# A change to a kernel

A Trainium2 kernel in Tile for eight cores. Each change is traced through the code before it is run; then its result is given, and at the end why.

## The inputs

From the reference program:

~~~python
kernel_name = 'mk_seq_preln_d1_jaxref_r4_bbcf32'
~~~

The reference program's inputs, by name, type and shape, before any split over the cores:

~~~text
L0_attn_x: bfloat16 [2, 2048, 512]
L0_attn_wq_w: bfloat16 [512, 512]
L0_attn_wq_b: bfloat16 [512]
L0_attn_wk_w: bfloat16 [512, 512]
L0_attn_wk_b: bfloat16 [512]
L0_attn_wkl_w: bfloat16 [512, 128]
L0_attn_wkl_b: bfloat16 [128]
L0_attn_wv_w: bfloat16 [512, 512]
L0_attn_wv_b: bfloat16 [512]
L0_attn_wvl_w: bfloat16 [512, 128]
L0_attn_wvl_b: bfloat16 [128]
L0_attn_upk_w: bfloat16 [16, 128, 32]
L0_attn_upk_b: bfloat16 [16, 32]
L0_attn_upv_w: bfloat16 [16, 128, 32]
L0_attn_upv_b: bfloat16 [16, 32]
L0_attn_wo_w: bfloat16 [512, 512]
L0_attn_wo_b: bfloat16 [512]
L0_ffn_gate_w: bfloat16 [8, 512]
L0_ffn_w_gate: bfloat16 [8, 512, 352]
L0_ffn_w_up: bfloat16 [8, 512, 352]
L0_ffn_w_down: bfloat16 [8, 352, 512]
L0_ffn_sw_gate: bfloat16 [512, 352]
L0_ffn_sw_up: bfloat16 [512, 352]
L0_ffn_sw_down: bfloat16 [352, 512]
~~~

## The kernel

This version passes the check below. Lines that stand in the diff are not repeated here, as marked.

~~~python
import concourse.bass as bass
import concourse.tile as tile
from concourse import mybir
from concourse.kernels.custom_comms.mesh import (
    tile_mesh_allgather_device,
    tile_mesh_alltoall_device,
)
F32 = mybir.dt.float32
F16 = mybir.dt.float16
BF16 = mybir.dt.bfloat16
ACT = mybir.ActivationFunctionType
ALU = mybir.AluOpType
AX = mybir.AxisListType
GROUPS = [list(range(8))]
NEG = -3.0e38
MASKV = -1.0e30
def input_shard_spec():
    hd = ("core_b", "hbm")
    return {
        "L0_attn_wq_w": (None, hd),
        "L0_attn_wq_b": (hd,),
        "L0_attn_upk_w": (hd, None, None),
        "L0_attn_upv_w": (hd, None, None),
        "L0_attn_upv_b": (hd, None),
    }
def kernel(tc, ins, outs):
    nc = tc.nc
    out = outs[0]
    A = lambda n: ins["L0_attn_" + n]
    Fi = lambda n: ins["L0_ffn_" + n]
# ... lines 31 to 36 stand in the diff
    with contextlib.ExitStack() as es:
# ... lines 38 to 72 stand in the diff
        for dc in range(4):
            nc.sync.dma_start(out=gw[:, dc, :], in_=Fi("gate_w")[:, dc * 128:(dc + 1) * 128].rearrange("e p -> p e"))
        xres = big.tile([128, 4, D], BF16, name="xres")
        for b in range(2):
            for j in range(4):
                nc.sync.dma_start(out=xres[64 * b:64 * b + 64, j, :],
                                  in_=xflat[bass.ds(pid * 64 + b * S + j * 512, 64), :])
        wob = cst.tile([128, D], BF16, name="wob")
        nc.sync.dma_start(out=wob[:], in_=A("wo_b")[:].unsqueeze(0).to_broadcast([128, D]))
        wg = big.tile([128, 4, NF], BF16, name="wg")
        wu = big.tile([128, 4, NF], BF16, name="wu")
        wd = big.tile([128, NCH, D], BF16, name="wd")
        for (t, rn, sn) in ((wg, "w_gate", "sw_gate"), (wu, "w_up", "sw_up")):
            for dc in range(4):
                nc.sync.dma_start(out=t[:, dc, 0:2816].rearrange("p (e f) -> p e f", e=8),
                                  in_=Fi(rn)[:, dc * 128:(dc + 1) * 128, :].rearrange("e p f -> p e f"))
            nc.sync.dma_start(out=t[:, :, 2816:3168], in_=Fi(sn)[:, :].rearrange("(c p) f -> p c f", p=128))
        nc.sync.dma_start(out=wd[:, 0:22, :],
                          in_=Fi("w_down")[:, :, :].rearrange("e f d -> (e f) d").rearrange("(c p) d -> p c d", p=128))
# ... lines 92 to 275 stand in the diff
            nc.gpsimd.tensor_tensor(out=xbs[j // 2][:, j % 2, :], in0=xres[:, j, :], in1=wob[:], op=ALU.add)
        for j in range(4):
            px = ps1.tile([128, 512], F32, name="px", tag="p1")
            av = at[j][:].rearrange("p (b g) t -> p g b t", b=2)
            for g in range(4):
# ... lines 281 to 296 stand in the diff
            nc.vector.max(out=v8[:], in_=lg[:])
            msk = wk_pool.tile([128, 8], F32, name="msk")
            nc.vector.tensor_scalar(msk[:], lg[:], v8[:, 1:2], None, op0=ALU.is_ge)
            nv = wk_pool.tile([128, 1], F32, name="nv")
            nc.vector.tensor_scalar(nv[:], v8[:, 0:1], -1.0, None, op0=ALU.mult)
            ex = wk_pool.tile([128, 8], F32, name="ex")
            nc.scalar.activation(ex[:], lg[:], ACT.Exp, bias=nv[:], scale=1.0)
            em = wk_pool.tile([128, 8], F32, name="em")
            sm = wk_pool.tile([128, 1], F32, name="sm")
            nc.vector.tensor_tensor(out=em[:], in0=ex[:], in1=msk[:], op=ALU.mult)
            nc.vector.tensor_reduce(out=sm[:], in_=em[:], axis=AX.X, op=ALU.add)
            rsm = wk_pool.tile([128, 1], F32, name="rsm")
            nc.vector.reciprocal(rsm[:], sm[:])
            gt = wk_pool.tile([128, 128], F16, name="gt")
            nc.gpsimd.memset(gt[:], 0.0)
            nc.vector.tensor_scalar(gt[:, 0:8], em[:], rsm[:], None, op0=ALU.mult)
            nc.vector.memset(gt[:, 8:9], 1.0)
            pg = ps1.tile([128, 128], F16, name="pg", tag="p1")
# ... lines 315 to 322 stand in the diff
            cs = slice(c * 128, c * 128 + m)
# ... lines 324 to 330 stand in the diff
                G = ps1.tile([128, 512], F32, name="G", tag="p1")
                nc.tensor.matmul(G[:m, :], lhsT=sel[:, cs], rhs=gT[:], start=True, stop=True)
                tt = wk_pool.tile([128, 512], F16, name="tt")
                nc.vector.tensor_tensor(out=tt[:m, :], in0=gu[:m, 1, :], in1=sg[:m, :], op=ALU.mult)
                nc.vector.tensor_tensor(out=hc(c)[0][:m, hc(c)[1], :], in0=G[:m, :], in1=tt[:m, :], op=ALU.mult)
# ... lines 336 to 347 stand in the diff
                tile_mesh_allgather_device(tc, ev[:], yo[:, fs], "R p f -> S p R f", replica_groups=GROUPS)
                for b in range(2):
                    nc.sync.dma_start(out=out[b, j * 512:(j + 1) * 512, fs].rearrange("(r t) d -> t r d", t=64),
                                      in_=ev[64 * b:64 * b + 64, :, :])
~~~

## The check

Each version is built for the chip and then run in the instruction-level simulator with its race detector on. The run must end, and the outputs must be finite and agree with the reference within bounds. A version can fail by a data race, a semaphore race, a deadlock, NaN or inf, wrong values, a read of memory that it has not written, or a refusal by the build. The simulator fills memory that was never written with NaN and refuses most reads of bytes that still belong to an earlier tile. Tile gives a tile its slot at its first write; tiles of one tag take their slots in the order in which the code first writes them, while other ready work may be reordered; a deadlock over slots is found when the kernel is built. The race detector takes semaphore waits and drains, with what follows from them, as order. Queue order serves between TensorE's matmuls and transposes, except in the row-tile case below; on another engine it does not order a compute instruction's write after an earlier compute instruction's read, whatever the distance. It also counts as data races, when nothing orders them, two engines on one PSUM bank and 32-partition quadrant, reads included; two matmuls from different row tiles of one tiling mode into one bank and quadrant; and two Pool instructions in which different Q7 cores both read or both write the same 16 partitions, the cores being counted from each operand's start partition. A wait on an engine's compute instruction covers its earlier compute instructions. Most reads of SBUF or PSUM bytes last written under another tensor's name are refused, padding included.

## Change 1, to the kernel above

~~~diff
--- before.py
+++ after.py
@@ -31,6 +31,7 @@
     x = A("x")
     S, D, NF = 2048, 512, 3168
     NCH = 25
+    SC = 32.0 ** -0.5
     pid = nc.partition_id()
     xflat = x[:, :, :].rearrange("b s d -> (b s) d")
     import contextlib
@@ -38,35 +39,44 @@
         cst = es.enter_context(tc.sbuf_pool(name="cst", bufs=1))
         wk_pool = es.enter_context(tc.sbuf_pool(name="wk", bufs=2))
         big = es.enter_context(tc.sbuf_pool(name="big", bufs=1))
-        ppool = es.enter_context(tc.sbuf_pool(name="pp", bufs=2))
-        ps1 = es.enter_context(tc.psum_pool(name="ps1", bufs=2))
+        ppool = es.enter_context(tc.sbuf_pool(name="pp", bufs=4))
+        ps1 = es.enter_context(tc.psum_pool(name="ps1", bufs=3))
         ps2 = es.enter_context(tc.psum_pool(name="ps2", bufs=2))
         psO = es.enter_context(tc.psum_pool(name="psO", bufs=1))
-        xt = big.tile([128, 16, D], BF16, name="xt")
-        for c in range(4):
-            src = xflat[bass.ds((pid // 4) * S + c * 512, 512), :]
-            eng = nc.sync if c % 2 == 0 else nc.scalar
-            eng.dma_start(out=xt[:, 4 * c:4 * c + 4, :], in_=src.rearrange("(t p) d -> p t d", p=128))
-        wq = cst.tile([128, 4, 128], BF16, name="wq")
-        nc.scalar.dma_start(out=wq[:], in_=A("wq_w")[:, :].rearrange("(c p) o -> p c o", p=128))
-        bq = cst.tile([128, 1], BF16, name="bq")
-        nc.scalar.dma_start(out=bq[:], in_=A("wq_b")[:].unsqueeze(1))
         wlat = {}
         for n in ("k", "v"):
             wT = big.tile([128, 4, D], BF16, name="w%sT" % n, tag="ev", bufs=4)
             wn = big.tile([128, 4, D], BF16, name="w%sn" % n, tag="ev", bufs=4)
-            nc.sync.dma_start(out=wn[:], in_=A("w%s_w" % n)[:, :].rearrange("(c p) o -> p c o", p=128))
             wl = cst.tile([128, 4, 128], BF16, name="w%sl" % n)
-            nc.scalar.dma_start(out=wl[:], in_=A("w%sl_w" % n)[:, :].rearrange("(c p) o -> p c o", p=128))
             up = cst.tile([128, 4, 32], BF16, name="up%s" % n)
-            nc.scalar.dma_start(out=up[:], in_=A("up%s_w" % n)[:, :, :].rearrange("h l e -> l h e"))
             wlat[n] = (wn, wT, wl, up)
+        xt = big.tile([128, 16, D], BF16, name="xt")
+        wq = cst.tile([128, 4, 128], BF16, name="wq")
+        bq = cst.tile([128, 2], BF16, name="bq")
         bv = cst.tile([128, 4], BF16, name="bv")
-        nc.scalar.dma_start(out=bv[:], in_=A("wv_b")[:].rearrange("(c p) -> p c", p=128))
         bvl = cst.tile([128, 1], BF16, name="bvl")
-        nc.scalar.dma_start(out=bvl[:], in_=A("wvl_b")[:].unsqueeze(1))
         upvb = cst.tile([128, 1], BF16, name="upvb")
-        nc.scalar.dma_start(out=upvb[:], in_=A("upv_b")[:, :].rearrange("h e -> (h e)").unsqueeze(1))
+        def xload(eng, c):
+            src = xflat[bass.ds((pid // 4) * S + c * 512, 512), :]
+            eng.dma_start(out=xt[:, 4 * c:4 * c + 4, :], in_=src.rearrange("(t p) d -> p t d", p=128))
+        nc.sync.dma_start(out=wlat["k"][0][:], in_=A("wk_w")[:, :].rearrange("(c p) o -> p c o", p=128))
+        nc.scalar.dma_start(out=wlat["k"][2][:], in_=A("wkl_w")[:, :].rearrange("(c p) o -> p c o", p=128))
+        nc.scalar.dma_start(out=wlat["k"][3][:], in_=A("upk_w")[:, :, :].rearrange("h l e -> l h e"))
+        nc.gpsimd.memset(bq[:], 0.0)
+        xload(nc.sync, 0)
+        nc.scalar.dma_start(out=wq[:], in_=A("wq_w")[:, :].rearrange("(c p) o -> p c o", p=128))
+        nc.scalar.dma_start(out=wlat["v"][0][:], in_=A("wv_w")[:, :].rearrange("(c p) o -> p c o", p=128))
+        xload(nc.sync, 1)
+        for s in range(2):
+            nc.scalar.dma_start(out=bq[64 * s:64 * s + 32, :],
+                                in_=A("wq_b")[:].rearrange("(pr s e) -> s e pr", s=2, e=32)[s])
+        nc.scalar.dma_start(out=wlat["v"][2][:], in_=A("wvl_w")[:, :].rearrange("(c p) o -> p c o", p=128))
+        nc.scalar.dma_start(out=wlat["v"][3][:], in_=A("upv_w")[:, :, :].rearrange("h l e -> l h e"))
+        xload(nc.sync, 2)
+        xload(nc.sync, 3)
+        nc.sync.dma_start(out=bv[:], in_=A("wv_b")[:].rearrange("(c p) -> p c", p=128))
+        nc.sync.dma_start(out=bvl[:], in_=A("wvl_b")[:].unsqueeze(1))
+        nc.sync.dma_start(out=upvb[:], in_=A("upv_b")[:, :].rearrange("h e -> (h e)").unsqueeze(1))
         wo = cst.tile([128, 4, D], BF16, name="wo")
         nc.sync.dma_start(out=wo[:], in_=A("wo_w")[:, :].rearrange("(c p) o -> p c o", p=128))
         gw = cst.tile([128, 4, 8], BF16, name="gw")
@@ -92,184 +102,311 @@
         nc.sync.dma_start(out=wd[:, 22:24, :], in_=Fi("sw_down")[0:256, :].rearrange("(c p) d -> p c d", p=128))
         nc.sync.dma_start(out=wd[0:96, 24, :], in_=Fi("sw_down")[256:352, :])
         ident = cst.tile([128, 128], F16, name="ident")
+        identb = cst.tile([128, 128], BF16, name="identb")
         nc.gpsimd.memset(ident[:], 1.0)
         nc.gpsimd.affine_select(out=ident[:], in_=ident[:], pattern=[[1, 128]], base=0, channel_multiplier=-1,
                                 compare_op=ALU.is_equal, fill=0.0)
-        identb = cst.tile([128, 128], BF16, name="identb")
         nc.gpsimd.tensor_copy(out=identb[:], in_=ident[:])
         ones = cst.tile([128, 32], BF16, name="ones")
         nc.gpsimd.memset(ones[:], 1.0)
-        orow = cst.tile([128, 128], BF16, name="orow")
-        nc.gpsimd.memset(orow[:], 0.0)
-        for h in range(4):
-            nc.vector.memset(orow[32 * h:32 * h + 1, :], 1.0)
-        mask = cst.tile([128, 512], F32, name="mask")
-        nc.gpsimd.memset(mask[:], 0.0)
-        nc.gpsimd.affine_select(out=mask[:, 384:512], in_=mask[:, 384:512], pattern=[[-1, 128]], base=0,
-                                channel_multiplier=1, compare_op=ALU.is_ge, fill=MASKV)
-        mE = cst.tile([128, 4, 128], BF16, name="mE")
-        mM = cst.tile([128, 4, 128], BF16, name="mM")
-        nc.gpsimd.memset(mE[:], 0.0)
-        nc.gpsimd.memset(mM[:], 0.0)
-        for h in range(4):
-            hs = slice(32 * h, 32 * h + 32)
-            nc.gpsimd.affine_select(out=mE[hs], in_=mE[hs], pattern=[[-32, 4], [1, 128]], base=0, channel_multiplier=-1,
+        mhalf = cst.tile([128, 4], F32, name="mhalf")
+        nc.gpsimd.memset(mhalf[:], -0.5)
+        arow = cst.tile([128, 1], F32, name="arow")
+        nc.gpsimd.memset(arow[:], 0.0)
+        for s in range(2):
+            nc.gpsimd.memset(arow[64 * s + 32:64 * s + 33, :], 1.0)
+        mE = cst.tile([128, 2, 128], BF16, name="mE")
+        m1 = cst.tile([128, 2, 128], BF16, name="m1")
+        m2 = cst.tile([128, 2, 128], BF16, name="m2")
+        for t in (mE, m1, m2):
+            nc.gpsimd.memset(t[:], 0.0)
+        for s in range(2):
+            hs = slice(64 * s, 64 * s + 64)
+            nc.gpsimd.affine_select(out=mE[hs], in_=mE[hs], pattern=[[-64, 2], [1, 128]], base=0, channel_multiplier=-1,
                                     compare_op=ALU.not_equal, fill=1.0)
-            nc.gpsimd.affine_select(out=mM[hs], in_=mM[hs], pattern=[[-32, 4], [1, 128]], base=0, channel_multiplier=-1,
+            nc.gpsimd.affine_select(out=m2[hs], in_=m2[hs], pattern=[[-64, 2], [1, 128]], base=0, channel_multiplier=-1,
                                     compare_op=ALU.is_ge, fill=MASKV)
-        negm = []
-        for t in range(4):
-            nm = cst.tile([128, 128], BF16, name="negm%d" % t)
+            nc.gpsimd.affine_select(out=m1[hs], in_=m1[hs], pattern=[[64, 2], [-1, 128]], base=0, channel_multiplier=1,
+                                    compare_op=ALU.is_ge, fill=MASKV)
+        ngm = []
+        for t in range(2):
+            nm = cst.tile([128, 2, 2, 128], F16, name="ngm%d" % t)
             nc.gpsimd.memset(nm[:], 0.0)
-            negm.append(nm)
+            ngm.append(nm)
+        wqp = cst.tile([128, 4, 2, 128], BF16, name="wqp")
+        nc.gpsimd.memset(wqp[:], 0.0)
+        wkp = cst.tile([128, 4, 2, 128], F16, name="wkp")
+        nc.gpsimd.memset(wkp[:], 0.0)
+        wvo = cst.tile([128, 4, 128], F16, name="wvo")
+        Vx = big.tile([128, 16, 128], F16, name="V")
+        strips = lambda t: t[:].rearrange("p c r (s e) -> p (c r s) e", s=2)[:, :, 0:32]
+        nc.gpsimd.tensor_copy(out=strips(wqp), in_=wq[:].rearrange("p c (h e) -> p (c h) e", e=32))
+        bqf = cst.tile([128, 2], F32, name="bqf")
+        nc.gpsimd.tensor_scalar(bqf[:], bq[:], SC, None, op0=ALU.mult)
+        sel = cst.tile([128, NF], F16, name="sel")
+        tieb = cst.tile([128, 8], F32, name="tieb")
         eps = cst.tile([128, 1], F32, name="eps")
-        nc.gpsimd.memset(eps[:], 1e-5)
-        sel = cst.tile([128, NF], F16, name="sel")
-        nc.gpsimd.memset(sel[:], 1.0)
-        nc.gpsimd.affine_select(out=sel[:], in_=sel[:], pattern=[[1, NF]], base=0, channel_multiplier=-352,
-                                compare_op=ALU.is_ge, fill=0.0)
-        nc.gpsimd.affine_select(out=sel[:], in_=sel[:], pattern=[[-1, NF]], base=351, channel_multiplier=352,
-                                compare_op=ALU.is_ge, fill=0.0)
-        tieb = cst.tile([128, 8], F32, name="tieb")
-        nc.gpsimd.iota(tieb[:], pattern=[[1, 8]], base=0, channel_multiplier=0, allow_small_or_imprecise_dtypes=True)
-        nc.gpsimd.tensor_scalar(tieb[:], tieb[:], -1e-6, 0.0, op0=ALU.mult, op1=ALU.add)
-        wown = {}
-        for n in ("k", "v"):
+        def late_constants():
+            nc.gpsimd.memset(eps[:], 1e-5)
+            nc.gpsimd.memset(sel[:], 1.0)
+            nc.gpsimd.affine_select(out=sel[:], in_=sel[:], pattern=[[1, NF]], base=0, channel_multiplier=-352,
+                                    compare_op=ALU.is_ge, fill=0.0)
+            nc.gpsimd.affine_select(out=sel[:], in_=sel[:], pattern=[[-1, NF]], base=351, channel_multiplier=352,
+                                    compare_op=ALU.is_ge, fill=0.0)
+            nc.gpsimd.iota(tieb[:], pattern=[[1, 8]], base=0, channel_multiplier=0, allow_small_or_imprecise_dtypes=True)
+            nc.gpsimd.tensor_scalar(tieb[:], tieb[:], -1e-6, 0.0, op0=ALU.mult, op1=ALU.add)
+        def fold(n):
             wn, wT, wl, up = wlat[n]
             for oc in range(4):
                 pt = ps1.tile([128, 512], BF16, name="pt", tag="p1")
                 for dc in range(4):
                     nc.tensor.transpose(pt[:, dc * 128:(dc + 1) * 128], wn[:, dc, oc * 128:(oc + 1) * 128], identb[:])
-                nc.vector.tensor_copy(out=wT[:, oc, :], in_=pt[:])
-            pw = ps2.tile([128, 512], F32, name="pw", tag="p2")
+                if oc % 2 == 0:
+                    nc.vector.tensor_copy(out=wT[:, oc, :], in_=pt[:])
+                else:
+                    nc.scalar.copy(wT[:, oc, :], pt[:])
+            pw = ps1.tile([128, 512], F32, name="pw", tag="p1")
             for oc in range(4):
                 nc.tensor.matmul(pw[:], lhsT=wl[:, oc, :], rhs=wT[:, oc, :], start=oc == 0, stop=oc == 3)
             wlT = cst.tile([128, D], F16, name="wl%sT" % n)
             nc.scalar.copy(wlT[:], pw[:])
-            pw2 = ps2.tile([128, 512], F32, name="pw2", tag="p2")
+            pw2 = ps1.tile([128, 512], F32, name="pw2", tag="p1")
             for dc in range(4):
                 nc.tensor.matmul(pw2[:, dc * 128:(dc + 1) * 128], lhsT=wlT[:, dc * 128:(dc + 1) * 128],
                                  rhs=up[:].rearrange("p h e -> p (h e)"), start=True, stop=True)
-            wo_n = cst.tile([128, 4, 128], F16, name="wown%s" % n)
-            nc.scalar.copy(wo_n[:].rearrange("p c o -> p (c o)"), pw2[:])
-            wown[n] = wo_n
-        pb = ps1.tile([128, 512], F32, name="pb", tag="p1")
-        for oc in range(4):
-            nc.tensor.matmul(pb[:, 0:1], lhsT=wlat["v"][2][:, oc, :], rhs=bv[:, oc:oc + 1], start=oc == 0, stop=oc == 3)
-        bvl2 = cst.tile([128, 1], F16, name="bvl2")
-        nc.vector.tensor_tensor(out=bvl2[:], in0=pb[:, 0:1], in1=bvl[:], op=ALU.add)
-        pb2 = ps1.tile([128, 512], F32, name="pb2", tag="p1")
-        nc.tensor.matmul(pb2[:, 0:1], lhsT=wlat["v"][3][:].rearrange("p h e -> p (h e)"), rhs=bvl2[:], start=True, stop=True)
+            if n == "k":
+                nc.vector.tensor_copy(out=strips(wkp), in_=pw2[:].rearrange("p (g e) -> p g e", e=32))
+            else:
+                nc.vector.tensor_copy(out=wvo[:].rearrange("p c o -> p (c o)"), in_=pw2[:])
         bvo = cst.tile([128, 1], F32, name="bvo")
-        nc.vector.tensor_tensor(out=bvo[:], in0=pb2[:, 0:1], in1=upvb[:], op=ALU.add)
-        bqf = cst.tile([128, 1], F32, name="bqf")
-        nc.vector.tensor_copy(out=bqf[:], in_=bq[:])
-        def layernorm(xin, xn_out, stat_src=None):
-            st = wk_pool.tile([128, 6], F32, name="st")
-            nc.vector.bn_stats(out=st[:], in_=xin)
-            mv = wk_pool.tile([128, 2], F32, name="mv")
-            nc.vector.bn_aggr(out=mv[:], in_=st[:])
-            sd = wk_pool.tile([128, 1], F32, name="sd")
-            nc.scalar.activation(sd[:], mv[:, 1:2], ACT.Sqrt, bias=eps[:], scale=1.0)
-            rs = wk_pool.tile([128, 1], F32, name="rs")
-            nc.vector.reciprocal(rs[:], sd[:])
-            nc.vector.tensor_scalar(xn_out, xin, mv[:, 0:1], rs[:], op0=ALU.subtract, op1=ALU.mult)
-        xnT = big.tile([128, 4, S], F16, name="xnT")
-        qT = big.tile([128, S], F16, name="qT")
-        kT = big.tile([128, S], F16, name="kT")
-        V = big.tile([128, 16, 128], F16, name="V")
-        SC = 32.0 ** -0.5
+        def vbias():
+            pb = ps1.tile([128, 512], F32, name="pb", tag="p1")
+            for oc in range(4):
+                nc.tensor.matmul(pb[:, 0:1], lhsT=wlat["v"][2][:, oc, :], rhs=bv[:, oc:oc + 1], start=oc == 0, stop=oc == 3)
+            bvl2 = cst.tile([128, 1], F16, name="bvl2")
+            nc.vector.tensor_tensor(out=bvl2[:], in0=pb[:, 0:1], in1=bvl[:], op=ALU.add)
+            pb2 = ps1.tile([128, 512], F32, name="pb2", tag="p1")
+            nc.tensor.matmul(pb2[:, 0:1], lhsT=wlat["v"][3][:].rearrange("p h e -> p (h e)"), rhs=bvl2[:], start=True, stop=True)
+            nc.vector.tensor_tensor(out=bvo[:], in0=pb2[:, 0:1], in1=upvb[:], op=ALU.add)
+        def norm_stats(src, nt):
+            st = wk_pool.tile([128, 4, 6], F32, name="st")
+            mv = wk_pool.tile([128, 4, 2], F32, name="mv")
+            for t in range(nt):
+                nc.vector.bn_stats(out=st[:, t, :], in_=src(t))
+            for t in range(nt):
+                nc.vector.bn_aggr(out=mv[:, t, :], in_=st[:, t, :])
+            ve = wk_pool.tile([128, 4], F32, name="ve")
+            nc.gpsimd.tensor_scalar(ve[:, :nt], mv[:, :nt, 1], 1e-5, None, op0=ALU.add)
+            rs = wk_pool.tile([128, 4], F32, name="rs")
+            nc.gpsimd.tensor_tensor(out=rs[:, :nt], in0=ve[:, :nt], in1=mhalf[:, :nt], op=ALU.pow)
+            return mv, rs
+        xnTs, qg, kc = [], [], []
         for c in range(4):
+            xnTs.append(big.tile([128, 4, 512], F16, name="xnT%d" % c))
+            kc.append(big.tile([128, 2, 512], F16, name="kc%d" % c))
+            for u in range(2):
+                qg.append(big.tile([128, 2, 256], F16, name="qg%d" % (2 * c + u)))
+        def ln(c):
+            mv, rs = norm_stats(lambda t: xt[:, 4 * c + t, :], 4)
             for t in range(4):
-                i = 4 * c + t
-                xn = wk_pool.tile([128, D], F16, name="xn")
-                layernorm(xt[:, i, :], xn[:])
+                xn = wk_pool.tile([128, D], F16, name="xn", bufs=4)
+                nc.vector.tensor_scalar(xn[:], xt[:, 4 * c + t, :], mv[:, t, 0:1], rs[:, t:t + 1],
+                                        op0=ALU.subtract, op1=ALU.mult)
                 pt = ps1.tile([128, 4, 128], F16, name="pt2", tag="p1")
                 for dc in range(4):
                     nc.tensor.transpose(pt[:, dc, :], xn[:, dc * 128:(dc + 1) * 128], ident[:])
-                nc.vector.tensor_copy(out=xnT[:, :, i * 128:(i + 1) * 128], in_=pt[:])
-            sl = slice(c * 512, (c + 1) * 512)
-            pq = ps2.tile([128, 512], F32, name="pq", tag="p2")
-            for dc in range(4):
-                nc.tensor.matmul(pq[:], lhsT=wq[:, dc, :], rhs=xnT[:, dc, sl], start=dc == 0, stop=dc == 3)
-            nc.vector.tensor_scalar(qT[:, sl], pq[:], bqf[:], SC, op0=ALU.add, op1=ALU.mult)
-            pk = ps2.tile([128, 512], F32, name="pk", tag="p2")
-            for dc in range(4):
-                nc.tensor.matmul(pk[:], lhsT=wown["k"][:, dc, :], rhs=xnT[:, dc, sl], start=dc == 0, stop=dc == 3)
-            nc.scalar.copy(kT[:, sl], pk[:])
+                nc.scalar.copy(xnTs[c][:, :, t * 128:(t + 1) * 128], pt[:])
+        def proj(c):
+            xc = xnTs[c]
+            pk = ps2.tile([128, 2, 512], F32, name="pk", tag="p2")
+            for pr in range(2):
+                for dc in range(4):
+                    nc.tensor.matmul(pk[:, pr, :], lhsT=wkp[:, dc, pr, :], rhs=xc[:, dc, :], start=dc == 0, stop=dc == 3)
+            nc.scalar.activation(kc[c][:], pk[:], ACT.Identity, bias=arow[:], scale=1.0)
+            pq = ps2.tile([128, 2, 512], F32, name="pq", tag="p2")
+            for pr in range(2):
+                for dc in range(4):
+                    nc.tensor.matmul(pq[:, pr, :], lhsT=wqp[:, dc, pr, :], rhs=xc[:, dc, :], start=dc == 0, stop=dc == 3)
+            for u in range(2):
+                for pr in range(2):
+                    nc.scalar.activation(qg[2 * c + u][:, pr, :], pq[:, pr, 256 * u:256 * u + 256], ACT.Identity,
+                                         bias=bqf[:, pr:pr + 1], scale=SC)
             pv = ps1.tile([128, 4, 128], F32, name="pv", tag="p1")
             for t in range(4):
-                i = 4 * c + t
-                for dc in range(4):
-                    nc.tensor.matmul(pv[:, t, :], lhsT=xnT[:, dc, i * 128:(i + 1) * 128], rhs=wown["v"][:, dc, :],
+                for dc in range(4):
+                    nc.tensor.matmul(pv[:, t, :], lhsT=xc[:, dc, t * 128:(t + 1) * 128], rhs=wvo[:, dc, :],
                                      start=dc == 0, stop=dc == 3)
-            nc.scalar.copy(V[:, 4 * c:4 * c + 4, :], pv[:])
-        at = []
-        for j in range(4):
-            negmT = wk_pool.tile([128, 512], BF16, name="negmT", tag="negmT", bufs=2)
-            for t in range(4):
-                i = 4 * j + t
-                mx = wk_pool.tile([128, 4, 4], F32, name="mx")
-                for c in range(j + 1):
-                    w = 512 if c < j else 128 * (t + 1)
+            nc.scalar.copy(Vx[:, 4 * c:4 * c + 4, :], pv[:])
+        mxs = {}
+        def p1_banks(g):
+            for t in range(2):
+                i = 2 * g + t
+                for c in range(i // 4 + 1):
+                    for pr in range(2):
+                        yield ("p1", g, t, c, pr)
+            yield ("fin", g)
+        def p1_bank(g, t, c, pr):
+            i = 2 * g + t
+            if (g, t) not in mxs:
+                mxs[(g, t)] = wk_pool.tile([128, 4, 4], F32, name="mx", tag="mx", bufs=4)
+            mx = mxs[(g, t)]
+            last = c == i // 4
+            w = 128 * (i % 4 + 1) if last else 512
+            ss = []
+            for s in range(2):
+                hs = slice(64 * s, 64 * s + 64)
+                s1 = ps1.tile([128, 512], F32, name="s1", tag="p1")
+                ss.append(s1)
+                nc.tensor.matmul(s1[:, :w], lhsT=qg[g][hs, pr, t * 128:(t + 1) * 128], rhs=kc[c][hs, pr, 0:w],
+                                 start=True, stop=not last)
+            if last:
+                for half in range(2):
+                    for s in range(2):
+                        hs = slice(64 * s, 64 * s + 64)
+                        nc.tensor.matmul(ss[s][:, w - 128:w], lhsT=mE[hs, half, :], rhs=m1[hs, half, :],
+                                         start=False, stop=half == 1)
+            for s in range(2):
+                nc.vector.tensor_reduce(out=mx[:, 2 * pr + s, c:c + 1], in_=ss[s][:, :w], axis=AX.X, op=ALU.max)
+        def p1_fin(g):
+            nm = ngm[g % 2]
+            for t in range(2):
+                ncol = (2 * g + t) // 4 + 1
+                nc.vector.tensor_reduce(out=nm[:, t, :, :].rearrange("p r (s e) -> p (r s) e", s=2)[:, :, 32],
+                                        in_=mxs[(g, t)][:, :, :ncol], axis=AX.X, op=ALU.max, negate=True)
+            pt = ps1.tile([128, 2, 256], F32, name="ptm", tag="p1")
+            for pr in range(2):
+                nc.tensor.matmul(pt[:, pr, :], lhsT=ident[:], rhs=qg[g][:, pr, :], start=True, stop=False)
+                for t in range(2):
+                    nc.tensor.matmul(pt[:, pr, t * 128:(t + 1) * 128], lhsT=nm[:, t, pr, :], rhs=ident[:],
+                                     start=False, stop=t == 1)
+            nc.scalar.copy(qg[g][:], pt[:])
+        Ps, ORs = {}, {}
+        def p2_scores(g, kp, pr):
+            diag = kp == g
+            s2 = ps2.tile([128, 2, 512], F32, name="s2", tag="p2")
+            w = 384 if diag else 512
+            for u in range(2):
+                kb = 2 * kp + u
+                q0 = 128 if diag and u == 1 else 0
+                for s in range(2):
+                    hs = slice(64 * s, 64 * s + 64)
+                    nc.tensor.matmul(s2[:, s, 256 * u:256 * u + 256 - q0],
+                                     lhsT=kc[kb // 4][hs, pr, (kb % 4) * 128:(kb % 4 + 1) * 128],
+                                     rhs=qg[g][hs, pr, q0:256], start=True, stop=not diag)
+                if diag:
+                    for half in range(2):
+                        for s in range(2):
+                            hs = slice(64 * s, 64 * s + 64)
+                            nc.tensor.matmul(s2[:, s, 256 * u:256 * u + 128], lhsT=mE[hs, half, :], rhs=m2[hs, half, :],
+                                             start=False, stop=half == 1)
+            P = ppool.tile([128, 2, 512], BF16, name="P")
+            nc.scalar.activation(P[:, :, :w], s2[:, :, :w], ACT.Exp)
+            Ps[(g, kp, pr)] = P
+        def p2_values(g, kp):
+            if kp == 0:
+                ORs[g] = psO.tile([128, 2, 256], F32, name="OR", tag="OR")
+            OR = ORs[g]
+            for u in range(2):
+                kb = 2 * kp + u
+                q0 = 128 if kp == g and u == 1 else 0
+                for o in range(2):
                     for h in range(4):
                         hs = slice(32 * h, 32 * h + 32)
-                        s1 = ps1.tile([128, 512], F32, name="s1", tag="p1")
-                        nc.tensor.matmul(s1[:, :w], lhsT=qT[hs, i * 128:(i + 1) * 128],
-                                         rhs=kT[hs, c * 512:c * 512 + w], start=True, stop=True)
-                        if c < j:
-                            nc.vector.tensor_reduce(out=mx[:, h, c:c + 1], in_=s1[:, :w], axis=AX.X, op=ALU.max)
-                        else:
-                            junk = wk_pool.tile([128, 512], BF16, name="junk")
-                            nc.vector.tensor_tensor_reduce(
-                                out=junk[:, :w], in0=s1[:, :w], in1=mask[:, 512 - w:512], scale=1.0, scalar=NEG,
-                                op0=ALU.add, op1=ALU.max, accum_out=mx[:, h, c:c + 1])
-                nc.vector.tensor_reduce(out=negm[t][:].rearrange("p (h r) -> p h r", r=32)[:, :, 0],
-                                        in_=mx[:, :, :j + 1], axis=AX.X, op=ALU.max, negate=True)
-                pt = ps1.tile([128, 128], BF16, name="ptm", tag="p1")
-                nc.tensor.transpose(pt[:], negm[t][:], identb[:])
-                nc.vector.tensor_copy(out=negmT[:, t * 128:(t + 1) * 128], in_=pt[:])
-            O = psO.tile([128, 512], F32, name="O", tag="O")
-            R = psO.tile([128, 512], F32, name="R", tag="R")
-            nkb = 4 * j + 4
-            for kb in range(nkb):
-                off = max(0, kb - 4 * j) * 128
-                w = 512 - off
-                P = ppool.tile([128, 4, 512], BF16, name="P")
-                for hp in range(2):
-                    s2 = ps2.tile([128, 2, 512], F32, name="s2", tag="p2")
-                    for hh in range(2):
-                        h = 2 * hp + hh
-                        hs = slice(32 * h, 32 * h + 32)
-                        nc.tensor.matmul(s2[:, hh, :w], lhsT=kT[hs, kb * 128:(kb + 1) * 128],
-                                         rhs=qT[hs, j * 512 + off:j * 512 + 512], start=True, stop=False)
-                        nc.tensor.matmul(s2[:, hh, :w], lhsT=orow[hs, :], rhs=negmT[hs, off:512],
-                                         start=False, stop=kb < 4 * j)
-                        if kb >= 4 * j:
-                            for r in range(4):
-                                nc.tensor.matmul(s2[:, hh, 0:128], lhsT=mE[hs, r, :], rhs=mM[hs, r, :],
-                                                 start=False, stop=r == 3)
-                    nc.scalar.activation(P[:, 2 * hp:2 * hp + 2, :w], s2[:, :, :w], ACT.Exp)
-                for h in range(4):
-                    hs = slice(32 * h, 32 * h + 32)
-                    nc.tensor.matmul(O[hs, off:512], lhsT=V[:, kb, hs], rhs=P[:, h, :w], start=kb == 0, stop=kb == nkb - 1,
-                                     tile_position=(0, 32 * h))
-                for h in range(4):
-                    hs = slice(32 * h, 32 * h + 32)
-                    nc.tensor.matmul(R[hs, off:512], lhsT=ones[:], rhs=P[:, h, :w], start=kb == 0, stop=kb == nkb - 1,
-                                     tile_position=(0, 32 * h))
-            rc = wk_pool.tile([128, 512], F32, name="rc", bufs=2)
-            nc.vector.reciprocal(rc[:], R[:])
-            an = wk_pool.tile([128, 512], F32, name="an", bufs=2)
-            nc.vector.tensor_tensor(out=an[:], in0=O[:], in1=rc[:], op=ALU.mult)
-            snd = wk_pool.tile([128, 8, 64], F16, name="snd", bufs=2)
-            nc.gpsimd.tensor_scalar(snd[:].rearrange("p r t -> p (r t)"), an[:], bvo[:], 0.0, op0=ALU.add, op1=ALU.add)
+                        P = Ps[(g, kp, h // 2)]
+                        nc.tensor.matmul(OR[hs, o, q0:256], lhsT=Vx[:, kb, hs] if o == 0 else ones[:],
+                                         rhs=P[:, h % 2, 256 * u:256 * u + 256 - q0], start=kb == 0 and o == 0,
+                                         stop=kb == 2 * g + 1, tile_position=(0, 32 * h), skip_group_check=True)
+        snds, at = {}, {}
+        def p2_fin(g):
+            OR = ORs[g]
+            j = g // 2
+            rc = wk_pool.tile([128, 256], F32, name="rc")
+            nc.vector.reciprocal(rc[:], OR[:, 1, :])
+            an = wk_pool.tile([128, 256], F32, name="an")
+            nc.vector.tensor_tensor(out=an[:], in0=OR[:, 0, :], in1=rc[:], op=ALU.mult)
+            if j not in snds:
+                snds[j] = wk_pool.tile([128, 8, 64], F16, name="snd", bufs=4)
+            u = g % 2
+            nc.gpsimd.tensor_scalar(snds[j][:, 4 * u:4 * u + 4, :].rearrange("p r t -> p (r t)"), an[:], bvo[:], 0.0,
+                                    op0=ALU.add, op1=ALU.add)
+        def exchange(j):
             aj = big.tile([128, 8, 64], F16, name="at%d" % j)
-            tile_mesh_alltoall_device(tc, aj[:], snd[:], replica_groups=GROUPS)
-            at.append(aj)
-        x1 = big.tile([128, 4, D], F32, name="x1", tag="xnT")
-        x2T = big.tile([128, 4, 512], F16, name="x2T")
-        gT = big.tile([128, 512], F16, name="gT")
+            tile_mesh_alltoall_device(tc, aj[:], snds[j][:], replica_groups=GROUPS)
+            at[j] = aj
+        def do_p1(items):
+            for it in items:
+                if it[0] == "p1":
+                    p1_bank(*it[1:])
+                else:
+                    p1_fin(it[1])
+        pend = []
+        def flush():
+            while pend:
+                p2_values(*pend.pop(0))
+        def weave(g, items):
+            items = list(items)
+            n = g + 1
+            for kp in range(n):
+                a, b = len(items) * kp // n, len(items) * (kp + 1) // n
+                mid = (a + b) // 2
+                do_p1(items[a:mid])
+                for pr in range(2):
+                    p2_scores(g, kp, pr)
+                do_p1(items[mid:b])
+                flush()
+                pend.append((g, kp))
+        E = mybir.EngineType
+        with tc.manual_schedule(engines={E.PE, E.Activation, E.DVE}):
+            fold("k")
+            ln(0)
+            fold("v")
+            vbias()
+            proj(0)
+            ln(1)
+            do_p1(p1_banks(0))
+            proj(1)
+            weave(0, p1_banks(1))
+            ln(2)
+            flush()
+            p2_fin(0)
+            late_constants()
+            weave(1, p1_banks(3))
+            proj(2)
+            flush()
+            p2_fin(1)
+        exchange(0)
+        with tc.manual_schedule(engines={E.PE, E.Activation, E.DVE}):
+            ln(3)
+            weave(3, p1_banks(5))
+            proj(3)
+            flush()
+            p2_fin(3)
+            weave(5, p1_banks(7))
+            flush()
+            p2_fin(5)
+            weave(7, p1_banks(6))
+            flush()
+            p2_fin(7)
+            weave(6, p1_banks(4))
+            flush()
+            p2_fin(6)
+        exchange(3)
+        with tc.manual_schedule(engines={E.PE, E.Activation, E.DVE}):
+            weave(4, p1_banks(2))
+            flush()
+            p2_fin(4)
+        exchange(2)
+        with tc.manual_schedule(engines={E.PE, E.Activation, E.DVE}):
+            weave(2, [])
+            flush()
+            p2_fin(2)
+        exchange(1)
+        def layernorm(xin, xn_out):
+            mv, rs = norm_stats(lambda t: xin, 1)
+            nc.vector.tensor_scalar(xn_out, xin, mv[:, 0, 0:1], rs[:, 0:1], op0=ALU.subtract, op1=ALU.mult)
+        x1s = [big.tile([128, D], F32, name="x1_%d" % j, tag="kc%d" % j) for j in range(4)]
+        x2T = [big.tile([128, 512], F16, name="x2T%d" % dc, tag="qg%d" % dc) for dc in range(4)]
+        gT = big.tile([128, 512], F16, name="gT", tag="qg4")
         nc.gpsimd.memset(gT[:], 0.0)
         xbs = [big.tile([128, 2, D], F32, name="xb%d" % k, tag="ev", bufs=4) for k in range(2)]
         for j in range(4):
@@ -281,16 +418,17 @@
                 atg = wk_pool.tile([128, 2, 64], F16, name="atg")
                 nc.gpsimd.tensor_copy(out=atg[:], in_=av[:, g, :, :])
                 nc.tensor.matmul(px[:], lhsT=atg[:].rearrange("p b t -> p (b t)"), rhs=wo[:, g, :], start=g == 0, stop=g == 3)
-            nc.vector.tensor_tensor(out=x1[:, j, :], in0=px[:], in1=xbs[j // 2][:, j % 2, :], op=ALU.add)
-            xn = wk_pool.tile([128, D], F16, name="xn2", tag="xn")
-            layernorm(x1[:, j, :], xn[:])
+            nc.vector.tensor_tensor(out=x1s[j][:], in0=px[:], in1=xbs[j // 2][:, j % 2, :], op=ALU.add)
+            xn = wk_pool.tile([128, D], F16, name="xn2", tag="xn", bufs=4)
+            layernorm(x1s[j][:], xn[:])
             pt = ps1.tile([128, 4, 128], F16, name="pt3", tag="p1")
             for dc in range(4):
                 nc.tensor.transpose(pt[:, dc, :], xn[:, dc * 128:(dc + 1) * 128], ident[:])
-            nc.vector.tensor_copy(out=x2T[:, :, j * 128:(j + 1) * 128], in_=pt[:])
+            for dc in range(4):
+                nc.vector.tensor_copy(out=x2T[dc][:, j * 128:(j + 1) * 128], in_=pt[:, dc, :])
             pl = ps1.tile([128, 512], F32, name="pl", tag="p1")
             for dc in range(4):
-                nc.tensor.matmul(pl[:, 0:8], lhsT=x2T[:, dc, j * 128:(j + 1) * 128], rhs=gw[:, dc, :], start=dc == 0, stop=dc == 3)
+                nc.tensor.matmul(pl[:, 0:8], lhsT=x2T[dc][:, j * 128:(j + 1) * 128], rhs=gw[:, dc, :], start=dc == 0, stop=dc == 3)
             lg = wk_pool.tile([128, 8], F32, name="lg")
             nc.vector.tensor_tensor(out=lg[:], in0=pl[:, 0:8], in1=tieb[:], op=ALU.add)
             v8 = wk_pool.tile([128, 8], F32, name="v8")
@@ -315,8 +453,8 @@
             nc.tensor.transpose(pg[:], gt[:], ident[:])
             nc.vector.tensor_copy(out=gT[:, j * 128:(j + 1) * 128], in_=pg[:])
         hTs = [big.tile([128, 16, 512], F16, name="hTa", tag="xt")]
-        for n in ("qT", "kT", "V"):
-            hTs.append(big.tile([128, 4, 512], F16, name="hT" + n, tag=n))
+        for n in range(3):
+            hTs.append(big.tile([128, 4, 512], F16, name="hTb%d" % n, tag="xnT%d" % n))
         hc = lambda c: (hTs[0], c) if c < 16 else (hTs[1 + (c - 16) // 4], (c - 16) % 4)
         for c in range(NCH):
             m = 128 if c < 24 else 96
@@ -324,7 +462,7 @@
             gu = ps2.tile([128, 2, 512], F32, name="gu", tag="p2")
             for k, wt in enumerate((wg, wu)):
                 for dc in range(4):
-                    nc.tensor.matmul(gu[:m, k, :], lhsT=wt[:, dc, cs], rhs=x2T[:, dc, :], start=dc == 0, stop=dc == 3)
+                    nc.tensor.matmul(gu[:m, k, :], lhsT=wt[:, dc, cs], rhs=x2T[dc][:], start=dc == 0, stop=dc == 3)
             sg = wk_pool.tile([128, 512], F16, name="sg")
             nc.scalar.activation(sg[:m, :], gu[:m, 0, :], ACT.Silu)
             if c < 22:
@@ -336,12 +474,12 @@
             else:
                 nc.vector.tensor_tensor(out=hc(c)[0][:m, hc(c)[1], :], in0=gu[:m, 1, :], in1=sg[:m, :], op=ALU.mult)
         for j in range(4):
-            py = psO.tile([128, 512], F32, name="py", tag="O" if j % 2 == 0 else "R")
+            py = psO.tile([128, 512], F32, name="py", tag="OR")
             for c in range(NCH):
                 m = 128 if c < 24 else 96
                 nc.tensor.matmul(py[:], lhsT=hc(c)[0][:m, hc(c)[1], j * 128:(j + 1) * 128], rhs=wd[:m, c, :], start=c == 0, stop=c == NCH - 1)
             yo = wk_pool.tile([128, 512], BF16, name="yo")
-            nc.vector.tensor_tensor(out=yo[:], in0=py[:], in1=x1[:, j, :], op=ALU.add)
+            nc.vector.tensor_tensor(out=yo[:], in0=py[:], in1=x1s[j][:], op=ALU.add)
             for hf in range(2):
                 fs = slice(256 * hf, 256 * hf + 256)
                 ev = big.tile([128, 8, 256], BF16, name="ev", tag="ev", bufs=4)
~~~

### Trace

1. Hunks in order.
- `SC` moves up.
- Pools: `pp` 2→4 bufs, `ps1` 2→3. The loads are reordered, and `bq` becomes `[128, 2]`, zeroed and then filled by two DMAs.
- Constants: `arow`, `mhalf`, `m1`, `m2`, `ngm`, `wqp`, `wkp` and `wvo` are new; `mask`, `mM`, `negm` and `orow` go.
- Attention: heads are padded to 64 rows, two per pair; `qg`/`kc`/`xnT` are split; `OR` joins O and R in one bank; the order is pinned by `manual_schedule`; `snd` gets 4 bufs.
- Tail: `x1s`, `x2T`, `gT` and `hTb` reuse the tags `kc`, `qg` and `xnT`; `py` uses tag `OR`.

2. PSUM space. Tag p1 takes 3 banks. Tag p2 has two slots of `[128, 2, 512]` F32, 4 banks. `OR` is 2×256×4 = 2048 bytes, 1 bank. That makes 8 of 8, and `py` fits the same bank.

3. SBUF space, bytes per partition.
- Old changed parts: xnT 16384, qT/kT/V 12288, x2T 4096, gT 1024, mask 2048, mE+mM 2048, negm 1024, orow 256, wown 2048, xn/junk/negmT 6144, rc+an 8192, snd 2048, P 8192, small 384. Sum 66176.
- New: xnT 16384, kc 8192, qg 8192, V 4096, three masks 1536, ngm 2048, wqp+wkp 4096, wvo 1024, xn 4096, rc+an 4096, snd 4096, P 8192, small about 704. Sum 66752.
- Unchanged: xt 16384, wg/wu/wd 76288, xres 4096, wob 1024, ev 16384, at 4096, sel 6336, wo 4096, wq 1024, wl 2048, up 512, wlT 2048, identities 512, tt/sg/yo/atg/gt 7168, small about 900. Sum about 142900.
- The total is near 209700, against about 208 KiB. Growth is about 600 bytes, so it fits.

4. Padding. `strips` merges (c r s) at steps 256, 128, 64 into sixteen blocks 64 apart and takes 32 columns of each. The source `p (c h) e` has the same sixteen blocks, with h = 2·pr + s. `bq` uses `"(pr s e) -> s e pr"`, the same order; its other rows hold the memset zero. All bytes of `wqp` and `wkp` are zeroed before the strips land, so no NaN enters a K=64 matmul.

5. Max row. `arow` puts 1.0 in rows 32 and 96 of `kc`, where `wkp` has zero columns. `qg` is SC·pq + SC·bq, zero in those rows during pass one, so the maxima are of plain scores. In `p1_fin`, -max goes to columns 32 and 96 of `nm`, and `lhsT=nm, rhs=ident` transposes it into rows 32 and 96. `lhsT=ident, rhs=qg` restores the other rows. Score plus 1·(-max) results. An F16-rounded max shifts numerator and denominator alike, so it cancels.

6. Are the accumulation bits safe in `ptm`? For pr=0 all three matmuls finish before pr=1 issues `start=True`. The PSUM page of the Trainium skill says a first matmul clears bits over the bank and leaves data, and no pr=0 matmul follows. Closed.

7. `OR` is sharper: two sums share a bank and quadrant. At kb=0, o=0, `start=kb == 0 and o == 0` clears quadrant h and overwrites columns 0:256. At o=1 the columns 256:512 have clear bits, so they overwrite. Later kb add. That is the first idiom that page lists: one first matmul, disjoint columns. At kb=0 q0 is 0 for every g, so all 256 columns start. The last kb=2g+1 has q0=128 and `P[..., 256:384]`, exactly what Exp wrote (w=384).

8. Different row tiles in one bank? `p1_bank` takes a separate `s1` per s, and the mask matmuls use the same `hs` as their bank. In `p2_scores`, `s2[:, s, :]` is one bank per s. `p2_values` uses all 128 rows and differs only by column tile. None share.

9. Masks. For half a and local row p, `mE` is 1 at column p+64a. `m1` keeps p+64a ≥ n (query row, key column); `m2` keeps n ≥ p+64a (key row, query column). Both sit on the right 128 columns: `w-128:w` in pass one, `256u:256u+128` on the diagonal of pass two. For i=5: c=1, w=256, block 128:256. Correct.

10. Pinned order as sequential execution. `proj(0)` and `proj(1)` precede `p1_banks(3)`, which reads kc0 and kc1. `p1_banks(5)` follows `proj(2)`; `p1_banks(7)` follows `proj(3)`. The groups run 0,1,3,5,7,6,4,2, each after its `p1_fin`. Slots: `P` holds two pending plus two new, 4 of 4, freed by `flush()` before the next pair. `s1` holds two of three. `OR` for the next g is first written after `p2_fin` of the previous. `mx` has 4 slots for at most two groups, and `snd` has 4 for four j. Every slot's earlier readers stand earlier in the code, so no cycle of waits forms.

11. Exchanges run 0,3,2,1, the same on every core. Each j has both halves: 0,1; 7,6; 5,4; 3,2. The tail indexes `at[j]` by key, so the changed order does not permute results.

12. Pool operands. `arow[64 * s + 32:64 * s + 33, :]` starts at partition 32 or 96, so a different core rewrites a partition the whole-tile memset wrote. Is that ordered? It is a write-after-write dependence on one tile, which Tile tracks. The GPSIMD page of the Trainium skill says consecutive Pool instructions are no barrier between cores, so a wait must be emitted. The old `mE[hs]` selects have this core shift too, but they also read. This rests on Tile's tracking and is not fully shown.

13. `ALU.pow` in a Pool `tensor_tensor` reads SBUF only, so the memory is legal; the Trainium skill does not say whether Pool takes pow. var+1e-5 is positive, so no NaN arises. DVE's pointer scalars `mv` and `rs` are both F32.

14. Tag reuse. `x1s` is 2048 bytes on kc's 2048, `x2T`/`gT` 1024 on qg's 1024, `hTb` 4096 on xnT's 4096. c=24 maps to `hTs[3]`, index 0. Each is written before it is read under its own name; `gT` is memset first.

15. Weighing. No fault follows from the lines. The riskiest new access is `OR`, closed by the single `start` per quadrant in step 7. The residual doubts are the Pool pow and the `arow` memsets. The forecast is that the check is passed.

Verdict before the run: it passes the check (chance of passing: 75 in 100).

### Result

The version passed the check.

## Why change 1 passed

A near version deadlocked:

~~~text
concourse.bass_interp.DeadlockException: Deadlock detected!
Tile gt_2892 (needed by I-2893, InstMemset from kernel.py::449) is waiting for a slot of tag 'gt' (without tag= or offset=, a tile's tag is its name) of pool 'wk' (bufs=2); all of that tag's slots are held by gt_2770, gt_2831.
Tile snd_1978 (needed by I-1979, InstTensorScalarPtr from kernel.py::330) is waiting for a slot of tag 'snd' (without tag= or offset=, a tile's tag is its name) of pool 'wk' (bufs=2); all of that tag's slots are held by snd_1264, snd_1591.
[cut]
~~~

From that version to this one:

~~~diff
--- before.py
+++ after.py
@@ -326,5 +326,5 @@
             nc.vector.tensor_tensor(out=an[:], in0=OR[:, 0, :], in1=rc[:], op=ALU.mult)
             if j not in snds:
-                snds[j] = wk_pool.tile([128, 8, 64], F16, name="snd")
+                snds[j] = wk_pool.tile([128, 8, 64], F16, name="snd", bufs=4)
             u = g % 2
             nc.gpsimd.tensor_scalar(snds[j][:, 4 * u:4 * u + 4, :].rearrange("p r t -> p (r t)"), an[:], bvo[:], 0.0,
~~~

The place that could most easily have broken is the slot count of tag `snd`. `p2_fin` takes one `snd` tile per j at its first group and fills it over two. The groups finish 0, 1, 3, 5, 7, 6, 4, 2, so after `exchange(0)` tiles j=1 (group 3), j=2 (group 5) and j=3 (group 7) all open before `exchange(3)`. j=2 is read only by `exchange(2)`, after group 4, and j=1 only by `exchange(1)`, after group 2. Three tiles are live together. `bufs=4` gives each of the four j its own slot.

The near version differs only in lacking `bufs=4`, so the pool's 2 applied. Its message has `snd_1978` waiting while `snd_1264` and `snd_1591` hold both slots; likely j=3, with j=1 and j=2 holding. Their release needs groups 2 and 4, whose `p2_fin` stands behind group 7's in the code, in later `manual_schedule` regions. The waiting write itself is on Pool, which is not pinned; the loop likely closes through `an`, whose two slots groups 7 and 6 hold until their `snd` writes, so group 4 gets none. The `gt` line is likely a consequence, since the tail comes after the exchanges.

The rule, a tag's tile waits for a slot until an earlier holder is released, comes from the message. The kernel before change 1 used `bufs=2` safely because each `snd` went straight to its all-to-all in the same loop trip. Three slots would fit this order; not run.

The trace in hindsight. Step 10 decided it with "`snd` has 4 for four j". It did not count that three are live at once, the reason two slots fail. Step 11's halves, "0,1; 7,6; 5,4; 3,2", hold. The recounts agree: 66176, 66752 and about 142900 bytes, 8 PSUM banks. Step 12 was left resting on Tile's tracking and step 13 on an unstated rule: the pass shows that the build and the simulator took the `arow` memsets and the Pool `pow`; it says nothing about the chip.

To carry over. Where a change reorders producers away from their consumers under a pinned schedule, count how many tiles of each tag are open at once, from first write to last reader, against that tag's `bufs`.
